# A change to a kernel

A Trainium2 kernel in Tile for eight cores. Each change is traced through the code before it is run; then its result is given, and at the end why.

## The inputs

From the reference program:

~~~python
kernel_name = 'mk_macaron_d1_jaxref_r8_70bdfe'
~~~

The reference program's inputs, by name, type and shape, before any split over the cores:

~~~text
L0_attn_x: bfloat16 [8, 512, 128]
L0_attn_wq: bfloat16 [128, 128]
L0_attn_wk: bfloat16 [128, 128]
L0_attn_wv: bfloat16 [128, 128]
L0_attn_wo: bfloat16 [128, 128]
L0_attn_norm1_w: bfloat16 [128]
L0_attn_norm2_w: bfloat16 [128]
L0_attn_w1: bfloat16 [512, 128]
L0_attn_w2: bfloat16 [128, 512]
L0_attn_w3: bfloat16 [512, 128]
L0_ffn_w1_w: bfloat16 [512, 128]
L0_ffn_w1_s: bfloat16 [512]
L0_ffn_w2_w: bfloat16 [512, 128]
L0_ffn_w2_s: bfloat16 [512]
L0_ffn_h1_w: bfloat16 [512, 512]
L0_ffn_h1_s: bfloat16 [512]
L0_ffn_h2_w: bfloat16 [512, 512]
L0_ffn_h2_s: bfloat16 [512]
L0_ffn_w3_w: bfloat16 [128, 512]
L0_ffn_w3_s: bfloat16 [128]
~~~

## The kernel

This version passes the check below. Lines that stand in the diff are not repeated here, as marked.

~~~python
from contextlib import ExitStack
import ml_dtypes
import numpy as np
import concourse.bass as bass
from concourse import mybir
F32 = mybir.dt.float32
BF = mybir.dt.bfloat16
I32 = mybir.dt.int32
ACT = mybir.ActivationFunctionType
ALU = mybir.AluOpType
AX = mybir.AxisListType
PSUM = bass.MemoryType.PSUM
ET = mybir.EngineType
EPS = 1e-5
RANKS = ("core_a", "core_b", "hbm")
# ... lines 16 to 22 stand in the diff
    pos = np.arange(512, dtype=np.float64)
    ang = pos[None, :] / np.power(10000.0, 2.0 * (dk // 2) / 8.0)[:, None]
    cos = np.cos(ang)
    sin = np.sin(ang) * np.where(dk % 2 == 0, -1.0, 1.0)[:, None]
    jm = ((p // 8) % 4)[:, None] == np.repeat(np.arange(4), 256)[None, :]
    return np.concatenate([cos, sin, jm], axis=1).astype(np.float32).astype(ml_dtypes.bfloat16)
def kernel(tc, ins, outs):
    nc = tc.nc
    I = {k[3:]: v[tuple(slice(None) for _ in v.shape)] for k, v in ins.items()}
    out = outs[0][:, :, :]
    ctab_d = nc.inline_tensor(_const_table(), name="ctab")
    with tc.tile_pool(name="sb", bufs=1) as sb, tc.tile_pool(name="wk", bufs=3) as wk, tc.tile_pool(
        name="pp", bufs=14
    ) as pp, ExitStack() as stack:
        P = {}
        def psum_phase(i, m):
            stack.close()
            P["m"] = m
            P["ps"] = stack.enter_context(tc.tile_pool(name=f"ps{i}", bufs=2, space=PSUM, reuse_waits="tile"))
        def s_tile(name):
# ... lines 43 to 49 stand in the diff
        def load_rows(name, key, eng):
            t = sb.tile([128, 4, I[key].shape[1]], BF, name=name)
# ... lines 52 to 58 stand in the diff
        nc.vector.memset(dum[:], 0.0)
        ident = sb.tile([128, 128], BF, name="ident")
        nc.gpsimd.memset(ident[:], 1.0)
        nc.gpsimd.affine_select(out=ident[:], in_=ident[:], compare_op=ALU.is_equal, fill=0.0, base=0, pattern=[[1, 128]], channel_multiplier=-1)
# ... lines 63 to 112 stand in the diff
            nc.scalar.copy(o, i)
        def transposes(blocks, name):
            pt = m_tile([128, len(blocks), 128], name, BF)
            for i, b in enumerate(blocks):
                nc.tensor.transpose(pt[:, i, :], in_=b, identity=ident[:])
            return pt
        def stats(src, name):
            T = len(src)
            st = wk.tile([128, T, 6], F32, name="st" + name, tag="st")
            mv = wk.tile([128, T, 2], F32, name="mv" + name, tag="mv")
            for i, s in enumerate(src):
                nc.vector.bn_stats(st[:, i, :], s)
                nc.vector.bn_aggr(mv[:, i, :], st[:, i, :])
            return mv
        def rsqrt(src_ap, n, name):
            r = wk.tile([128, n], F32, name="r" + name, tag="rs")
            nc.gpsimd.tensor_tensor(r[:], src_ap, neghalf[:, 0:n], op=ALU.pow)
            return r
        def to_T(xn, n, dst, evac):
            pt = transposes([xn[:, i, :] for i in range(n)], "ptT")
            evac(dst, pt[:].rearrange("p a b -> p (a b)"))
        def layernorm_T(src, n, name, dst, evac):
            mv = stats(src, name)
            ve = wk.tile([128, n], F32, name="ve" + name, tag="ve")
            nc.vector.tensor_scalar(ve[:], mv[:, :, 1], EPS, None, op0=ALU.add)
            r = rsqrt(ve[:], n, name)
            xn = wk.tile([128, n, 128], BF, name="xn" + name, tag="xn")
            for i in range(n):
                nc.vector.tensor_scalar(xn[:, i, :], src[i], mv[:, i, 0:1], r[:, i : i + 1], op0=ALU.subtract, op1=ALU.mult)
            to_T(xn, n, dst, evac)
        def gate_mm(wa, wb, xT, W, c0, cols, tag, name):
            nch = cols // W
# ... lines 145 to 151 stand in the diff
        def gate_silu(p, dst, W, c0, cols, name):
            sl = wk.tile([128, cols], BF, name="sl" + name, tag="sl")
            nc.scalar.activation(sl[:], p[:, 0, :], ACT.Silu)
            nc.vector.tensor_tensor(flat(dst[:, c0 : c0 + cols // W, :]), p[:, 1, :], sl[:], op=ALU.mult)
        def gate_tanh(p, dst, W, c0, cols, name):
            th = wk.tile([128, cols], F32, name="th" + name, tag="th")
            nc.scalar.activation(th[:], p[:, 0, :], ACT.Tanh, scale=0.5)
            u = wk.tile([128, cols], F32, name="u" + name, tag="u")
            nc.vector.scalar_tensor_tensor(u[:], th[:], 1.0, p[:, 0, :], op0=ALU.add, op1=ALU.mult)
            nc.vector.scalar_tensor_tensor(flat(dst[:, c0 : c0 + cols // W, :]), u[:], 0.5, p[:, 1, :], op0=ALU.mult, op1=ALU.mult)
        def hid_mm(wT, src, W, c0, name):
# ... lines 163 to 169 stand in the diff
        def down(a, wT, n, name):
# ... lines 171 to 177 stand in the diff
            ve = wk.tile([128, n], F32, name="ve" + name, tag="ve")
            nc.vector.tensor_scalar(ve[:], mv[:, :, 1], EPS, None, op0=ALU.add)
            return mv, rsqrt(ve[:], n, name)
        def ln_apply(src, n, mv, r, name):
            xn = wk.tile([128, n, 128], BF, name="xn" + name, tag="xn")
# ... lines 183 to 199 stand in the diff
        a1 = [sb.tile([128, 4, 256], BF, name=f"a1{g}") for g in range(2)]
        a2 = [sb.tile([128, 4, 256], BF, name=f"a2{g}") for g in range(2)]
        zz = [sb.tile([128, 2, 128], F32, name=f"zz{g}") for g in range(2)]
        hT = [sb.tile([128, 256], BF, name=f"hT{g}") for g in range(2)]
        qm = sb.tile([128, 4, 512], BF, name="qm")
        qk = [sb.tile([128, 2, 256], BF, name=f"qk{g}") for g in range(2)]
        mx = sb.tile([128, 2, 2], F32, name="mx")
        cn = sb.tile([128, 4, 16, 8], BF, name="cn")
        cxt, prs, sc, dmp = {}, {}, {}, {}
# ... lines 209 to 251 stand in the diff
            s = s_tile("sc")
            for gi in range(2):
                r0 = 32 * (2 * gp + gi)
                nc.tensor.matmul(
                    s[:, gi, :],
                    lhsT=qk[kb // 2][r0 : r0 + 32, 1, (kb % 2) * 128 : (kb % 2) * 128 + 128],
                    rhs=qm[r0 : r0 + 32, :, qb * 128 : qb * 128 + 128],
                    start=True,
                    stop=True,
                    tile_position=(r0, 0),
                )
            return s
        def expo(qb, gp, kb, s):
            pr = pp.tile([128, 2, 512], BF, name="pr", tag="pr")
            nc.scalar.activation(pr[:], s[:], ACT.Exp, scale=SCALE)
            if kb == qb:
                v = pr[:].rearrange("p g (n w) -> p (g n) w", w=128)
                nc.gpsimd.affine_select(out=v, in_=v, compare_op=ALU.is_ge, fill=0.0, base=0, pattern=[[0, 8], [1, 128]], channel_multiplier=-1)
            prs[(qb, gp, kb)] = pr
        def av(qb, gp):
            if gp == 0:
                cxt[qb] = P["ps"].tile([128, 16, 9], F32, name="cx", tag="cx", bufs=1)
            for gi in range(2):
                for j in range(4):
                    h = 4 * (2 * gp + gi) + j
                    for kb in range(qb + 1):
                        nc.tensor.matmul(cxt[qb][:, h, :], lhsT=prs[(qb, gp, kb)][:, gi, j * 128 : j * 128 + 128], rhs=vaug[:, kb, h, :], start=(kb == 0), stop=(kb == qb))
        def normalise(qb):
            cx = cxt[qb]
            rc = wk.tile([128, 16, 1], F32, name="rc", tag="rc")
            nc.vector.reciprocal(rc[:], cx[:, :, 8:9])
            nc.vector.tensor_tensor(cn[:, qb], cx[:, :, 0:8], rc[:].to_broadcast([128, 16, 8]), op=ALU.mult)
        class Grp:
            pass
        grp = []
        for gi, tl in enumerate([(0, 1), (2,), (3,)]):
            G = Grp()
            G.tl, G.n, G.W, G.name = tl, len(tl), 128 * len(tl), f"g{gi}"
            for nm, shape, dt in (
                ("y", [128, G.n, 128], F32),
                ("zx", [128, G.n, 128], F32),
                ("x2", [128, G.n, 128], F32),
                ("yT", [128, G.W], BF),
                ("f", [128, 4, G.W], BF),
                ("xT", [128, G.W], BF),
                ("h0", [128, 4, G.W], BF),
                ("a1", [128, 4, G.W], BF),
                ("a2", [128, 4, G.W], BF),
                ("x3", [128, G.n, 128], BF),
                ("every", [128, 8, G.W], BF),
            ):
                setattr(G, nm, sb.tile(shape, dt, name=nm + G.name))
            G.xh = x1[tl[0] // 2][:, tl[0] % 2 : tl[0] % 2 + G.n, :]
            G.zh = zz[tl[0] // 2][:, tl[0] % 2 : tl[0] % 2 + G.n, :]
            grp.append(G)
        def gated(G, wa, wb, xT, dst, cols, name):
            prev = None
            for c0 in range(0, 4, cols // G.W):
                p = gate_mm(wa, wb, xT, G.W, c0, cols, "m", name)
                if prev is not None:
                    gate_tanh(prev[0], dst, G.W, prev[1], cols, name)
                prev = (p, c0)
                yield
            gate_tanh(prev[0], dst, G.W, prev[1], cols, name)
            yield
        def post1(G, cols, evac):
            n, tl = G.n, G.tl
            pt = transposes([cn[:, t].rearrange("p h d -> p (h d)") for t in tl], "ptc")
            cT = wk.tile([128, n, 128], BF, name="cT", tag="cT")
            evac(cT[:], pt[:])
# ... lines 322 to 328 stand in the diff
            nc.vector.tensor_tensor(ms[:], mv[:, :, 0], mv[:, :, 0], op=ALU.mult)
            nc.vector.scalar_tensor_tensor(ms[:], mv[:, :, 1], EPS, ms[:], op0=ALU.add, op1=ALU.add)
            r = rsqrt(ms[:], n, "c" + G.name)
            nc.gpsimd.tensor_tensor(G.zx[:], G.xh, G.y[:], op=ALU.add)
            yield
            hn = wk.tile([128, n, 128], BF, name="hm", tag="xn")
            for i in range(n):
                nc.vector.tensor_scalar(hn[:, i, :], G.y[:, i, :], r[:, i : i + 1], None, op0=ALU.mult)
            yield
            to_T(hn, n, G.yT[:], evac)
            yield
            yield from gated(G, g1T, g3T, G.yT[:], G.f, cols, "s" + G.name)
            pd = down(G.f, g2T, n, "e" + G.name)
            nc.vector.tensor_tensor(G.x2[:], pd[:], G.zx[:], op=ALU.add)
            x2 = [G.x2[:, i, :] for i in range(n)]
            mv, r = ln_stats(x2, n, "d" + G.name)
            yield
            xn = ln_apply(x2, n, mv, r, "d" + G.name)
# ... lines 347 to 353 stand in the diff
                for c0 in range(0, 4, nch):
                    p = hid_mm(wT, src, G.W, c0, nm + G.name)
                    hid_act(p, dst, G.W, c0)
                    yield
            pd = down(G.a2, w3T, G.n, "k" + G.name)
            nc.vector.tensor_tensor(G.x3[:], pd[:], G.x2[:], op=ALU.add)
            yield
# ... lines 361 to 469 stand in the diff
        def step_bg():
            for g in list(bg):
                try:
                    next(g)
# ... lines 474 to 500 stand in the diff
        first = True
        while bg:
            step_bg()
            next(p3)
        preload(ACT.Gelu)
        rest = post2(grp[0]), post2(grp[1])
        live = [p3, *rest]
        def chain(*gs):
            for g in gs:
                yield from g
        others = chain(*rest)
        alive = True
        for _ in p3:
            next(others, None)
        for _ in others:
            pass
        for _ in post2(grp[2]):
            pass
        stack2.close()
        with tc.collective(replica_groups=[list(range(8))], shared_outs=[G.every[:] for G in grp], sems=3) as cc:
            for G, sem in zip(grp, cc.sems):
                cc.remote_dma_broadcast_einops(G.every[:], G.x3[:].rearrange("p t d -> p (t d)"), remote_sem=sem, repeat="R p f -> S p R f")
            for G, sem in zip(grp, cc.sems):
                cc.wait_inc(sem, 16, acquire=[G.every[:]])
        for G, eng in zip(grp, (nc.sync, nc.sync, nc.sync)):
            for i, t in enumerate(G.tl):
                eng.dma_start(
                    out=out[:, 128 * t : 128 * t + 128, :].rearrange("b p d -> p b d"),
                    in_=G.every[:, :, i * 128 : i * 128 + 128],
                )
~~~

## The check

Each version is built for the chip and then run in the instruction-level simulator with its race detector on. The run must end, and the outputs must be finite and agree with the reference within bounds. A version can fail by a data race, a semaphore race, a deadlock, NaN or inf, wrong values, a read of memory that it has not written, or a refusal by the build. The simulator fills memory that was never written with NaN and refuses most reads of bytes that still belong to an earlier tile. Tile gives a tile its slot at its first write; tiles of one tag take their slots in the order in which the code first writes them, while other ready work may be reordered; a deadlock over slots is found when the kernel is built.

## Change 1, to the kernel above

~~~diff
--- before.py
+++ after.py
@@ -16,7 +16,13 @@
 SCALE = float(1.0 / np.sqrt(8.0))
 SAFE = 40.0
 def input_shard_spec():
-    return {"L0_attn_x": (RANKS, None, None)}
+    rows = (RANKS, None)
+    spec = {"L0_attn_x": (RANKS, None, None)}
+    for k in ("attn_wq", "attn_wk", "attn_wv", "attn_wo", "attn_w1", "attn_w2", "attn_w3", "ffn_h1_w", "ffn_h2_w", "ffn_w3_w"):
+        spec["L0_" + k] = rows
+    for k in ("ffn_h1_s", "ffn_h2_s", "ffn_w3_s"):
+        spec["L0_" + k] = (RANKS,)
+    return spec
 def _const_table():
     p = np.arange(128)
     dk = p % 8
@@ -43,7 +49,7 @@
             return P["ps"].tile([128, 2, 512], F32, name=name, tag="s", bufs=2)
         def m_tile(shape, name, dt=F32):
             return P["ps"].tile(shape, dt, name=name, tag="m", bufs=P["m"])
-        psum_phase(1, 4)
+        psum_phase(1, 3)
         xb = sb.tile([128, 4, 128], BF, name="xb")
         def load_x(g, eng):
             eng.dma_start(out=xb[:, 2 * g : 2 * g + 2, :], in_=I["attn_x"][0, 256 * g : 256 * g + 256].rearrange("(t p) d -> p t d", p=128))
@@ -52,7 +58,7 @@
             eng.dma_start(out=t[:], in_=I[key].rearrange("(p c) d -> p c d", c=4))
             return t
         def load_vec(name, key, c, eng):
-            t = sb.tile([128, c], BF, name=name)
+            t = sb.tile([I[key].shape[0] // c, c], BF, name=name)
             eng.dma_start(out=t[:], in_=I[key].rearrange("(p c) -> p c", c=c))
             return t
         dum = sb.tile([128, 512], BF, name="dum")
@@ -63,50 +69,63 @@
         neghalf = sb.tile([128, 8], F32, name="neghalf")
         nc.gpsimd.memset(neghalf[:], -0.5)
         vaug = sb.tile([128, 4, 16, 9], BF, name="vaug")
+        def load_plain(name, key, eng):
+            t = sb.tile(list(I[key].shape), BF, name=name)
+            eng.dma_start(out=t[:], in_=I[key])
+            return t
         load_x(0, nc.sync)
         fw1 = load_rows("fw1", "ffn_w1_w", nc.scalar)
         s1b = load_vec("s1b", "ffn_w1_s", 4, nc.sync)
-        fw2 = load_rows("fw2", "ffn_w2_w", nc.sync)
+        fw2 = load_rows("fw2", "ffn_w2_w", nc.scalar)
+        fh1 = load_plain("fh1", "ffn_h1_w", nc.sync)
+        t1b = load_vec("t1b", "ffn_h1_s", 1, nc.sync)
         s2b = load_vec("s2b", "ffn_w2_s", 4, nc.scalar)
         load_x(1, nc.sync)
-        fh1 = load_rows("fh1", "ffn_h1_w", nc.sync)
-        t1b = load_vec("t1b", "ffn_h1_s", 4, nc.sync)
-        fh2 = load_rows("fh2", "ffn_h2_w", nc.sync)
-        t2b = load_vec("t2b", "ffn_h2_s", 4, nc.sync)
-        fw3 = sb.tile([128, 512], BF, name="fw3")
-        nc.sync.dma_start(out=fw3[:], in_=I["ffn_w3_w"])
+        fh2 = load_plain("fh2", "ffn_h2_w", nc.sync)
+        t2b = load_vec("t2b", "ffn_h2_s", 1, nc.sync)
+        fw3 = load_plain("fw3", "ffn_w3_w", nc.sync)
         s3b = load_vec("s3b", "ffn_w3_s", 1, nc.sync)
-        n1b = load_vec("n1b", "attn_norm1_w", 1, nc.sync)
-        aw = sb.tile([128, 4, 128], BF, name="aw")
+        aw = sb.tile([16, 4, 128], BF, name="aw")
         for i, k in enumerate(("wq", "wk", "wv", "wo")):
             nc.sync.dma_start(out=aw[:, i, :], in_=I["attn_" + k])
+        n1b = load_vec("n1b", "attn_norm1_w", 1, nc.sync)
+        gw1 = load_plain("gw1", "attn_w1", nc.sync)
+        gw3 = load_plain("gw3", "attn_w3", nc.sync)
+        gw2 = load_plain("gw2", "attn_w2", nc.sync)
+        n2b = load_vec("n2b", "attn_norm2_w", 1, nc.sync)
         ctab = sb.tile([128, 2048], BF, name="ctab_sb")
         nc.sync.dma_start(out=ctab[:], in_=ctab_d[:, :])
         cosT = ctab[:, 0:512]
         sinT = ctab[:, 512:1024]
         jmask = ctab[:, 1024:2048].rearrange("p (j q) -> p j q", j=4)
-        n2b = load_vec("n2b", "attn_norm2_w", 1, nc.sync)
-        gw1 = load_rows("gw1", "attn_w1", nc.sync)
-        gw3 = load_rows("gw3", "attn_w3", nc.sync)
-        gw2 = sb.tile([128, 512], BF, name="gw2")
-        nc.sync.dma_start(out=gw2[:], in_=I["attn_w2"])
-        nf = sb.tile([128, 2], F32, name="nf")
         tiny = sb.tile([128, 2], F32, name="tiny")
         nc.vector.memset(tiny[:], 0.0)
         def preload(fn):
             return nc.scalar.activation(tiny[:, 1:2], tiny[:, 0:1], fn)
-        def after(later, *earlier):
-            for e in earlier:
-                tc.add_manual_dep(later.ins, e.ins.name, mybir.DependencyInfo(mybir.DependencyClass.NoSync, mybir.DependencyReason.DATA), reason="act table order")
         w1T = sb.tile([128, 4, 128], BF, name="w1T")
         w2T = sb.tile([128, 4, 128], BF, name="w2T")
-        h1T = sb.tile([128, 4, 4, 128], BF, name="h1T")
-        h2T = sb.tile([128, 4, 4, 128], BF, name="h2T")
-        w3T = sb.tile([128, 4, 128], BF, name="w3T")
-        awT = sb.tile([128, 6, 128], BF, name="awT")
-        g1T = sb.tile([128, 4, 128], BF, name="g1T")
-        g3T = sb.tile([128, 4, 128], BF, name="g3T")
-        g2T = sb.tile([128, 4, 128], BF, name="g2T")
+        GW = (256, 256, 352)
+        my = [sb.tile([128, n], BF, name=f"my{i}") for i, n in enumerate(GW)]
+        ev = [sb.tile([128, 8, n], BF, name=f"ev{i}") for i, n in enumerate(GW)]
+        def hT_w(i):
+            v = ev[i][:].rearrange("p r (k o) -> p r k o", k=4)
+            return lambda k, c: v[:, 2 * c : 2 * c + 2, k, :]
+        h1T, h2T = hT_w(0), hT_w(1)
+        E3 = ev[2]
+        def w3T(k):
+            return E3[:, :, 16 * k : 16 * k + 16]
+        def g2T(k):
+            return E3[:, :, 80 + 16 * k : 96 + 16 * k]
+        woT = E3[:, :, 64:80]
+        awT = [E3[:, :, 272 + 16 * i : 288 + 16 * i] for i in range(5)]
+        def g1T(c):
+            return E3[:, 2 * c : 2 * c + 2, 144:208]
+        def g3T(c):
+            return E3[:, 2 * c : 2 * c + 2, 208:272]
+        def fw1T(c):
+            return w1T[:, c, :]
+        def fw2T(c):
+            return w2T[:, c, :]
         def dcopy(o, i):
             nc.vector.tensor_copy(o, i)
         def acopy(o, i):
@@ -145,7 +164,7 @@
             p = s_tile("pg" + name) if cols == 512 else m_tile([128, 2, cols], "pg" + name)
             for a, w in enumerate((wa, wb)):
                 for c in range(nch):
-                    nc.tensor.matmul(p[:, a, c * W : c * W + W], lhsT=w[:, c0 + c, :], rhs=xT, start=True, stop=True)
+                    nc.tensor.matmul(p[:, a, c * W : c * W + W], lhsT=w(c0 + c), rhs=xT, start=True, stop=True)
             return p
         def flat(ap):
             return ap.rearrange("p c w -> p (c w)")
@@ -163,7 +182,7 @@
             p = m_tile([128, 512], "ph" + name)
             for c in range(512 // W):
                 for k in range(4):
-                    nc.tensor.matmul(p[:, c * W : c * W + W], lhsT=wT[:, k, c0 + c, :], rhs=src[:, k, :], start=(k == 0), stop=(k == 3))
+                    nc.tensor.matmul(p[:, c * W : c * W + W], lhsT=wT(k, c0 + c), rhs=src[:, k, :], start=(k == 0), stop=(k == 3))
             return p
         def hid_act(p, dst, W, c0):
             nc.scalar.activation(flat(dst[:, c0 : c0 + 512 // W, :]), p[:], ACT.Gelu)
@@ -171,7 +190,7 @@
             p = m_tile([128, n, 128], "pd" + name)
             for t in range(n):
                 for k in range(4):
-                    nc.tensor.matmul(p[:, t, :], lhsT=a[:, k, t * 128 : t * 128 + 128], rhs=wT[:, k, :], start=(k == 0), stop=(k == 3))
+                    nc.tensor.matmul(p[:, t, :], lhsT=a[:, k, t * 128 : t * 128 + 128], rhs=wT(k), start=(k == 0), stop=(k == 3))
             return p
         def ln_stats(src, n, name):
             mv = stats(src, name)
@@ -183,17 +202,6 @@
             for i in range(n):
                 nc.vector.tensor_scalar(xn[:, i, :], src[i], mv[:, i, 0:1], r[:, i : i + 1], op0=ALU.subtract, op1=ALU.mult)
             return xn
-        def prep_scale(w, s, name):
-            ws = sb.tile([128, 4, 512], BF, name="ws_" + name)
-            for c in range(4):
-                nc.vector.tensor_scalar(ws[:, c, :], w[:, c, :], s[:, c : c + 1], None, op0=ALU.mult)
-            return ws[:].rearrange("p c (i k) -> p c k i", k=4)
-        def prep_T(sv, dst, c, ev):
-            pt = m_tile([128, 2, 4, 128], "pth", BF)
-            for cc in range(2):
-                for k in range(4):
-                    nc.tensor.transpose(pt[:, cc, k, :], in_=sv[:, c + cc, k, :], identity=ident[:])
-            ev(dst[:, :, c : c + 2, :], pt[:].rearrange("p c k i -> p k c i"))
         x1 = [sb.tile([128, 2, 128], F32, name=f"x1_{g}") for g in range(2)]
         xT = [sb.tile([128, 256], BF, name=f"xT{g}") for g in range(2)]
         h0 = [sb.tile([128, 4, 256], BF, name=f"h0{g}") for g in range(2)]
@@ -209,43 +217,54 @@
         def filler(n=1):
             for _ in range(n):
                 nc.tensor.matmul(dmp["t"][:], lhsT=dum[:, 0:128], rhs=dum[:], start=True, stop=True)
-        AI = [{}, {}]
-        def ai_stats(g):
-            mv = stats([x1[g][:, i, :] for i in range(2)], f"b{g}")
-            ve = wk.tile([128, 4], F32, name=f"ve2{g}", tag="ve2")
-            nc.vector.tensor_scalar(ve[:, 0:2], mv[:, :, 1], 1.0 + EPS, EPS * EPS, op0=ALU.mult, op1=ALU.add)
-            nc.vector.tensor_scalar(ve[:, 2:4], mv[:, :, 1], EPS, None, op0=ALU.add)
-            AI[g]["mv"] = mv
-            AI[g]["r"] = rsqrt(ve[:, 0:2], 2, f"b{g}")
-            AI[g]["rz"] = rsqrt(ve[:, 2:4], 2, f"bz{g}")
-        def ai_T(g):
-            hn = ln_apply([x1[g][:, i, :] for i in range(2)], 2, AI[g]["mv"], AI[g]["r"], f"hn{g}")
-            to_T(hn, 2, hT[g][:], dcopy)
-        def ai_qkv(g):
-            pa = m_tile([128, 2, 256], "pqk")
-            pb = m_tile([128, 2, 256], "pqks")
-            for i in range(2):
-                nc.tensor.matmul(pa[:, i, :], lhsT=awT[:, i, :], rhs=hT[g][:], start=True, stop=True)
-            for i in range(2):
-                nc.tensor.matmul(pb[:, i, :], lhsT=awT[:, 4 + i, :], rhs=hT[g][:], start=True, stop=True)
-            AI[g]["pa"], AI[g]["pb"] = pa, pb
-        def ai_v(g, ev):
-            pv = m_tile([128, 2, 16, 8], "pv")
-            for t in range(2):
-                nc.tensor.matmul(pv[:, t, :, :], lhsT=hT[g][:, t * 128 : t * 128 + 128], rhs=awT[:, 2, :], start=True, stop=True)
-            ev(vaug[:, 2 * g : 2 * g + 2, :, 0:8], pv[:])
-        def ai_rope(g, lo, w):
+        class Unit:
+            pass
+        def unit(tl):
+            U = Unit()
+            U.n, U.g, U.i0 = len(tl), tl[0] // 2, tl[0] % 2
+            U.lo, U.W, U.tl = 128 * U.i0, 128 * U.n, tl
+            U.x = [x1[U.g][:, U.i0 + i, :] for i in range(U.n)]
+            U.name = f"u{tl[0]}"
+            return U
+        units = [unit((0,)), unit((1,)), unit((2, 3))]
+        def ai_stats(U):
+            U.mv = stats(U.x, "b" + U.name)
+            U.ve = sb.tile([128, 2, U.n], F32, name="ve2" + U.name)
+            nc.vector.tensor_scalar(U.ve[:, 0, :], U.mv[:, :, 1], 1.0 + EPS, EPS * EPS, op0=ALU.mult, op1=ALU.add)
+        def ai_pow(U):
+            U.r = rsqrt(U.ve[:, 0, :], U.n, "b" + U.name)
+        def ai_z(U):
+            nc.vector.tensor_scalar(U.ve[:, 1, :], U.mv[:, :, 1], EPS, None, op0=ALU.add)
+            rz = rsqrt(U.ve[:, 1, :], U.n, "bz" + U.name)
+            yield
+            for i in range(U.n):
+                nc.vector.tensor_scalar(zz[U.g][:, U.i0 + i, :], U.x[i], U.mv[:, i, 0:1], rz[:, i : i + 1], op0=ALU.subtract, op1=ALU.mult)
+            yield
+        def ai_T(U):
+            hn = ln_apply(U.x, U.n, U.mv, U.r, "hn" + U.name)
+            to_T(hn, U.n, hT[U.g][:, U.lo : U.lo + U.W], dcopy)
+        def ai_qkv(U):
+            h = hT[U.g][:, U.lo : U.lo + U.W]
+            U.pa = m_tile([128, 2, U.W], "pqk")
+            U.pb = m_tile([128, 2, U.W], "pqks")
+            for p, o in ((U.pa, 0), (U.pb, 3)):
+                for i in range(2):
+                    nc.tensor.matmul(p[:, i, :], lhsT=awT[o + i], rhs=h, start=True, stop=True)
+        def ai_v(U, ev_):
+            pv = m_tile([128, U.n, 16, 8], "pv")
+            for t in range(U.n):
+                nc.tensor.matmul(pv[:, t, :, :], lhsT=hT[U.g][:, U.lo + t * 128 : U.lo + t * 128 + 128], rhs=awT[2], start=True, stop=True)
+            ev_(vaug[:, U.tl[0] : U.tl[0] + U.n, :, 0:8], pv[:])
+        def ai_rope(U):
+            w = U.W
             t1 = wk.tile([128, 2, w], BF, name="t1", tag="t1")
             t2 = wk.tile([128, 2, w], BF, name="t2", tag="t2")
-            sl = slice(g * 256 + lo, g * 256 + lo + w)
-            ls = slice(lo, lo + w)
-            nc.vector.tensor_tensor(t1[:], AI[g]["pa"][:, :, ls], cosT[:, sl].unsqueeze(1).to_broadcast([128, 2, w]), op=ALU.mult)
-            nc.vector.tensor_tensor(t2[:], AI[g]["pb"][:, :, ls], sinT[:, sl].unsqueeze(1).to_broadcast([128, 2, w]), op=ALU.mult)
-            nc.vector.tensor_tensor(qk[g][:, :, ls], t1[:], t2[:], op=ALU.add)
-            nc.vector.tensor_tensor(qm[:, :, sl], qk[g][:, 0, ls].unsqueeze(1).to_broadcast([128, 4, w]), jmask[:, :, 0:w], op=ALU.mult)
-        def ai_z(g):
-            for i in range(2):
-                nc.vector.tensor_scalar(zz[g][:, i, :], x1[g][:, i, :], AI[g]["mv"][:, i, 0:1], AI[g]["rz"][:, i : i + 1], op0=ALU.subtract, op1=ALU.mult)
+            sl = slice(U.tl[0] * 128, U.tl[0] * 128 + w)
+            ls = slice(U.lo, U.lo + w)
+            nc.vector.tensor_tensor(t1[:], U.pa[:], cosT[:, sl].unsqueeze(1).to_broadcast([128, 2, w]), op=ALU.mult)
+            nc.vector.tensor_tensor(t2[:], U.pb[:], sinT[:, sl].unsqueeze(1).to_broadcast([128, 2, w]), op=ALU.mult)
+            nc.vector.tensor_tensor(qk[U.g][:, :, ls], t1[:], t2[:], op=ALU.add)
+            nc.vector.tensor_tensor(qm[:, :, sl], qk[U.g][:, 0, ls].unsqueeze(1).to_broadcast([128, 4, w]), jmask[:, :, 0:w], op=ALU.mult)
         def ai_max(g):
             nc.vector.tensor_reduce(mx[:, g, :], qk[g][:], axis=AX.X, op=ALU.max, apply_absolute_value=True)
         def scores(qb, gp, kb):
@@ -322,7 +341,7 @@
             yield
             po = m_tile([128, n, 128], "po")
             for i in range(n):
-                nc.tensor.matmul(po[:, i, :], lhsT=cT[:, i, :], rhs=awT[:, 3, :], start=True, stop=True)
+                nc.tensor.matmul(po[:, i, :], lhsT=cT[:, i, :], rhs=woT, start=True, stop=True)
             nc.vector.tensor_tensor(G.y[:], po[:], G.zh, op=ALU.add)
             mv = stats([G.y[:, i, :] for i in range(n)], "c" + G.name)
             ms = wk.tile([128, n], F32, name="ms", tag="ms")
@@ -347,7 +366,7 @@
             yield
             to_T(xn, n, G.xT[:], evac)
             yield
-            yield from gated(G, w1T, w2T, G.xT[:], G.h0, cols, "h" + G.name)
+            yield from gated(G, fw1T, fw2T, G.xT[:], G.h0, cols, "h" + G.name)
         def post2(G):
             nch = 512 // G.W
             for wT, src, dst, nm in ((h1T, G.h0, G.a1, "i"), (h2T, G.a1, G.a2, "j")):
@@ -361,109 +380,125 @@
         stack2 = ExitStack()
         stack2.enter_context(tc.manual_schedule(engines={ET.PE, ET.Activation, ET.DVE, ET.Pool}))
         preload(ACT.Silu)
-        dmp["t"] = s_tile("warm")[:, 0, :]
-        filler(8)
+        dmp["t"] = P["ps"].tile([128, 512], F32, name="dmt", tag="dm", bufs=1)
+        filler(7)
         xs = [[xb[:, 2 * g + i, :] for i in range(2)] for g in range(2)]
-        mv0, r0 = ln_stats(xs[0], 2, "a0")
         wsc = [sb.tile([128, 4, 128], BF, name=f"ws{i}") for i in range(2)]
-        nc.vector.tensor_tensor(wsc[0][:], fw1[:], s1b[:].unsqueeze(2).to_broadcast([128, 4, 128]), op=ALU.mult)
+        fh1s = sb.tile([64, 512], BF, name="fh1s")
+        fh2s = sb.tile([64, 512], BF, name="fh2s")
+        fw3s = sb.tile([16, 512], BF, name="fw3s")
         s2f = sb.tile([128, 4], F32, name="s2f")
-        nc.scalar.copy(s2f[:], s2b[:])
-        for c in range(4):
-            nc.scalar.mul(wsc[1][:, c, :], fw2[:, c, :], s2f[:, c : c + 1])
-        pt1 = transposes([wsc[0][:, c, :] for c in range(4)], "ptw")
-        pt2 = transposes([wsc[1][:, c, :] for c in range(4)], "ptw")
-        xn0 = ln_apply(xs[0], 2, mv0, r0, "a0")
-        acopy(w1T[:], pt1[:])
-        dcopy(w2T[:], pt2[:])
-        to_T(xn0, 2, xT[0][:], acopy)
-        h1s_t = sb.tile([128, 4, 512], BF, name="ws_h1")
-        h1s = h1s_t[:].rearrange("p c (i k) -> p c k i", k=4)
-        def sc_h1(cs):
-            for c in cs:
-                nc.vector.tensor_scalar(h1s_t[:, c, :], fh1[:, c, :], t1b[:, c : c + 1], None, op0=ALU.mult)
-        sc_h1((0, 1))
-        mv1, r1 = ln_stats(xs[1], 2, "a1")
-        nc.gpsimd.memset(vaug[:], 1.0)
-        pA = [gate_mm(w1T, w2T, xT[0][:], 256, c, 512, "s", "a") for c in (0, 2)]
-        prep_T(h1s, h1T, 0, dcopy)
-        gate_silu(pA[0], h0[0], 256, 0, 512, "a")
-        sc_h1((2, 3))
-        gate_silu(pA[1], h0[0], 256, 2, 512, "a")
-        xn1 = ln_apply(xs[1], 2, mv1, r1, "a1")
-        prep_T(h1s, h1T, 2, acopy)
-        to_T(xn1, 2, xT[1][:], dcopy)
-        h2s = prep_scale(fh2, t2b, "h2")
-        pB = [gate_mm(w1T, w2T, xT[1][:], 256, c, 512, "s", "b") for c in (0, 2)]
-        gate_silu(pB[0], h0[1], 256, 0, 512, "b")
-        gate_silu(pB[1], h0[1], 256, 2, 512, "b")
-        preload(ACT.Gelu)
-        for c in (0, 2):
-            p = hid_mm(h1T, h0[0], 256, c, "b0")
-            hid_act(p, a1[0], 256, c)
-        prep_T(h2s, h2T, 0, dcopy)
-        prep_T(h2s, h2T, 2, dcopy)
-        p = hid_mm(h1T, h0[1], 256, 0, "b1")
-        hid_act(p, a1[1], 256, 0)
-        fw3s = sb.tile([128, 512], BF, name="fw3s")
-        nc.vector.tensor_scalar(fw3s[:], fw3[:], s3b[:], 0.5, op0=ALU.mult, op1=ALU.mult)
-        nc.vector.tensor_copy(nf[:, 0:1], n1b[:])
-        nc.vector.tensor_copy(nf[:, 1:2], n2b[:])
+        def small_T(pt, o, blk):
+            n = blk.shape[0]
+            nc.tensor.transpose(pt[:, o : o + n], in_=blk, identity=ident[0:n, 0:n])
+        with tc.collective(replica_groups=[list(range(8))], shared_outs=[e[:] for e in ev], sems=3) as cc:
+            def send(i):
+                cc.remote_dma_broadcast_einops(ev[i][:], my[i][:], remote_sem=cc.sems[i], repeat="R p f -> S p R f")
+                cc.wait_inc(cc.sems[i], 16, acquire=[ev[i][:]])
+            mv0, r0 = ln_stats(xs[0], 2, "a0")
+            nc.vector.tensor_scalar(fh1s[:], fh1[:], t1b[:], None, op0=ALU.mult)
+            nc.vector.tensor_tensor(wsc[0][:], fw1[:], s1b[:].unsqueeze(2).to_broadcast([128, 4, 128]), op=ALU.mult)
+            nc.scalar.copy(s2f[:], s2b[:])
+            for c in range(3):
+                nc.scalar.mul(wsc[1][:, c, :], fw2[:, c, :], s2f[:, c : c + 1])
+            nc.vector.tensor_scalar(wsc[1][:, 3, :], fw2[:, 3, :], s2f[:, 3:4], None, op0=ALU.mult)
+            pth = m_tile([128, 256], "pth1", BF)
+            for k in range(4):
+                small_T(pth, 64 * k, fh1s[:].rearrange("p (i k) -> p k i", k=4)[:, k, :])
+            pt1 = transposes([wsc[0][:, c, :] for c in range(4)], "ptw")
+            dcopy(my[0][:], pth[:])
+            send(0)
+            acopy(w1T[:], pt1[:])
+            pt2 = transposes([wsc[1][:, c, :] for c in range(4)], "ptw")
+            xn0 = ln_apply(xs[0], 2, mv0, r0, "a0")
+            dcopy(w2T[:], pt2[:])
+            to_T(xn0, 2, xT[0][:], acopy)
+            nc.vector.tensor_scalar(fh2s[:], fh2[:], t2b[:], None, op0=ALU.mult)
+            mv1, r1 = ln_stats(xs[1], 2, "a1")
+            pth = m_tile([128, 256], "pth2", BF)
+            for k in range(4):
+                small_T(pth, 64 * k, fh2s[:, 128 * k : 128 * k + 128])
+            dcopy(my[1][:], pth[:])
+            send(1)
+            nc.gpsimd.memset(vaug[:], 1.0)
+            pA = [gate_mm(fw1T, fw2T, xT[0][:], 256, c, 512, "s", "a") for c in (0, 2)]
+            xn1 = ln_apply(xs[1], 2, mv1, r1, "a1")
+            gate_silu(pA[0], h0[0], 256, 0, 512, "a")
+            to_T(xn1, 2, xT[1][:], dcopy)
+            gate_silu(pA[1], h0[0], 256, 2, 512, "a")
+            pB = [gate_mm(fw1T, fw2T, xT[1][:], 256, c, 512, "s", "b") for c in (0, 2)]
+            nc.vector.tensor_scalar(fw3s[:], fw3[:], s3b[:], 0.5, op0=ALU.mult, op1=ALU.mult)
+            p3 = m_tile([128, 320], "pth3", BF)
+            for k in range(4):
+                small_T(p3, 16 * k, fw3s[:, 128 * k : 128 * k + 128])
+                small_T(p3, 80 + 16 * k, gw2[:, 128 * k : 128 * k + 128])
+            small_T(p3, 64, aw[:, 3, :])
+            small_T(p3, 144, gw1[:])
+            small_T(p3, 208, gw3[:])
+            for i in range(3):
+                small_T(p3, 272 + 16 * i, aw[:, i, :])
+            dcopy(my[2][:, 0:144], p3[:, 0:144])
+            nc.vector.tensor_scalar(my[2][:, 144:272], p3[:, 144:272], n2b[:], None, op0=ALU.mult)
+            nc.vector.tensor_scalar(my[2][:, 272:320], p3[:, 272:320], n1b[:], None, op0=ALU.mult)
+            for t in range(2):
+                nc.vector.tensor_copy(
+                    my[2][:, 320:352].rearrange("p (m t) -> p m t", t=2)[:, :, t],
+                    my[2][:, 272:304].rearrange("p (m t) -> p m t", t=2)[:, :, 1 - t],
+                )
+            send(2)
+            gate_silu(pB[0], h0[1], 256, 0, 512, "b")
+            gate_silu(pB[1], h0[1], 256, 2, 512, "b")
+            preload(ACT.Gelu)
+            for g in range(2):
+                for c in (0, 2):
+                    p = hid_mm(h1T, h0[g], 256, c, f"b{g}")
+                    hid_act(p, a1[g], 256, c)
         for c in (0, 2):
             p = hid_mm(h2T, a1[0], 256, c, "c0")
             hid_act(p, a2[0], 256, c)
-        fw3v = fw3s[:].rearrange("p (i k) -> p k i", k=4)
-        pt = transposes([fw3v[:, k, :] for k in range(4)], "ptw3")
-        dcopy(w3T[:], pt[:])
-        p = hid_mm(h1T, h0[1], 256, 2, "b1")
-        hid_act(p, a1[1], 256, 2)
+        p = hid_mm(h2T, a1[1], 256, 0, "c1")
+        hid_act(p, a2[1], 256, 0)
         pd = down(a2[0], w3T, 2, "d0")
-        nc.vector.tensor_tensor(x1[0][:], pd[:], xb[:, 0:2, :], op=ALU.add)
-        ai_stats(0)
-        pt = transposes([aw[:, i, :] for i in range(4)], "ptaw")
-        nc.vector.tensor_scalar(awT[:, 0:3, :], pt[:, 0:3, :], nf[:, 0:1], None, op0=ALU.mult)
-        nc.vector.tensor_copy(awT[:, 3, :], pt[:, 3, :])
-        sw_o = awT[:, 4:6, :].rearrange("p a (m t) -> p a m t", t=2)
-        sw_i = awT[:, 0:2, :].rearrange("p a (m t) -> p a m t", t=2)
-        for t in range(2):
-            nc.gpsimd.tensor_copy(sw_o[:, :, :, t], sw_i[:, :, :, 1 - t])
-        p0 = hid_mm(h2T, a1[1], 256, 0, "c1")
-        hid_act(p0, a2[1], 256, 0)
-        p1 = hid_mm(h2T, a1[1], 256, 2, "c1")
-        hid_act(p1, a2[1], 256, 2)
+        for i in range(2):
+            nc.vector.tensor_tensor(x1[0][:, i, :], pd[:, i, :], xb[:, i, :], op=ALU.add)
+            ai_stats(units[i])
+            ai_pow(units[i])
+        p = hid_mm(h2T, a1[1], 256, 2, "c1")
+        hid_act(p, a2[1], 256, 2)
         preload(ACT.Exp)
-        ai_T(0)
-        ai_qkv(0)
-        pd = down(a2[1], w3T, 2, "d1")
-        ai_rope(0, 0, 128)
-        ai_v(0, acopy)
-        nc.vector.tensor_tensor(x1[1][:], pd[:], xb[:, 2:4, :], op=ALU.add)
-        ai_rope(0, 128, 128)
-        ai_stats(1)
+        filler(2)
+        ai_T(units[0])
+        filler(1)
+        ai_qkv(units[0])
+        pdB = down(a2[1], w3T, 2, "d1")
+        ai_rope(units[0])
+        ai_T(units[1])
+        ai_v(units[0], acopy)
+        ai_qkv(units[1])
+        filler(2)
+        ai_v(units[1], acopy)
+        ai_rope(units[1])
+        nc.vector.tensor_tensor(x1[1][:], pdB[:], xb[:, 2:4, :], op=ALU.add)
+        ai_stats(units[2])
         psum_phase(2, 2)
         dmp["t"] = P["ps"].tile([128, 512], F32, name="dmt", tag="dm", bufs=1)
         work = [(qb, gp, kb) for qb in range(4) for gp in range(2) for kb in [qb, *range(qb)]]
         def side_b():
-            ai_T(1)
-            yield
-            ai_qkv(1)
-            yield
-            ai_rope(1, 0, 256)
-            yield
-            ai_v(1, dcopy)
-            yield
-            ai_z(0)
-            ai_z(1)
-            yield
-            for wt, dst in ((gw1, g1T), (gw3, g3T)):
-                pt = transposes([wt[:, c, :] for c in range(4)], "ptg")
-                nc.vector.tensor_scalar(dst[:], pt[:], nf[:, 1:2], None, op0=ALU.mult)
-                yield
-            g2v = gw2[:].rearrange("p (i k) -> p k i", k=4)
-            pt = transposes([g2v[:, k, :] for k in range(4)], "ptg2")
-            dcopy(g2T[:], pt[:])
-            yield
+            U = units[2]
+            ai_pow(U)
+            yield
+            ai_T(U)
+            yield
+            ai_qkv(U)
+            yield
+            ai_rope(U)
+            yield
+            ai_v(U, dcopy)
+            yield
+            for U in units:
+                yield from ai_z(U)
             ai_max(0)
+            yield
             ai_max(1)
             yield
         bg = [side_b()]
@@ -474,27 +509,31 @@
                 except StopIteration:
                     bg.remove(g)
         pend = []
+        LAG = 2
+        def flush_av():
+            q_, g_, _ = pend.pop(0)
+            av(q_, g_)
+            if g_ == 1:
+                normalise(q_)
+                for G in grp[:-1]:
+                    if G.tl[-1] == q_:
+                        bg.append(post1(G, 256, dcopy))
         sc[0] = scores(*work[0])
         sc[1] = scores(*work[1])
         for i, (qb, gp, kb) in enumerate(work):
             expo(qb, gp, kb, sc.pop(i))
-            if i >= 2:
+            if i >= 1:
                 step_bg()
-            if pend and i - pend[0][2] >= 1:
-                q_, g_, _ = pend.pop(0)
-                av(q_, g_)
-                if g_ == 1:
-                    normalise(q_)
-                    for G in grp[:-1]:
-                        if G.tl[-1] == q_:
-                            bg.append(post1(G, 256, dcopy))
+            if pend and i - pend[0][2] >= LAG:
+                flush_av()
             filler(1)
             if i + 2 < len(work):
                 sc[i + 2] = scores(*work[i + 2])
             if i + 1 == len(work) or work[i + 1][:2] != (qb, gp):
                 pend.append((qb, gp, i))
-        for q_, g_, _ in pend:
-            av(q_, g_)
+        while pend[:-1]:
+            flush_av()
+        av(*pend[0][:2])
         normalise(3)
         psum_phase(3, 4)
         p3 = post1(grp[2], 512, acopy)
~~~

### Trace

1. The hunks in the diff's order.
   - `input_shard_spec`: ten matrices and three scale vectors become row shards over eight ranks.
   - `psum_phase(1, 3)`: tag `m` goes from 4 to 3 banks in phase 1.
   - Loads: `load_vec` takes its partition count from the shard, `load_plain` is new, `aw` becomes [16,4,128].
   - Weights: `my`/`ev` tiles of 256, 256 and 352 columns, with views as functions of chunk.
   - `gate_mm`, `hid_mm`, `down`: weights become calls.
   - `prep_scale`, `prep_T` removed; `AI` dicts become three `Unit` objects.
   - Main body: bank `dm` added, a first collective with three sends around the phase 1 compute.
   - `side_b`, `LAG = 2`, `flush_av`: a new interleave.

2. Shard shapes. `fh1` is [64,512], `t1b` [64,1], `fw3` and `gw2` [16,512], `s3b` [16,1], `gw1` and `gw3` [64,128], each `aw` slice [16,128]. `s1b` still divides 512 by 4 to give [128,4]. Every `tensor_scalar` pairs 64 with 64 or 16 with 16 partitions, all starting at partition 0.

3. Do the hidden units still line up? `fw1` comes through `"(p c) d -> p c d"`, so `h0[p,c]` holds unit 4p+c. The h1 transpose takes `"p (i k) -> p k i"`, so block k, partition i is input 4i+k, which matches. The h1 output for chunk c is ranks 2c and 2c+1 with 64 rows each, unit 128c+p, natural order. h2 reads `fh2s[:, 128 * k : 128 * k + 128]`, natural; w3 likewise. `g1T(c)` gives natural units and `g2T` contracts naturally. The orders agree.

4. Columns of `my[2]`: w3 at 0:64, wo 64:80, g2 80:144, g1 144:208, g3 208:272, q/k/v 272:320, swapped q/k 320:352. Transposes fill 0:320 of `p3` exactly; the copies cover 0:144, 144:272 (n2), 272:320 (n1); two strided copies fill 320:352. wo is left unscaled, as before. `awT[3]` is 320:336 and `ai_qkv` uses o=3. No column is sent unwritten.

5. Operand legality. `small_T` multiplies an [n,128] block by `ident[0:n, 0:n]`, giving [128,n] bf16 with even counts at even offsets. The Trainium skill's PSUM page says such transposes place each element correctly when each pair is an aligned word; offsets 16k, 64k, 80+16k qualify. They never accumulate, so sharing a bank is harmless. Weights as [128,2,64] or [128,8,16] are partition-first strided patterns; `scores` already uses a 3-D rhs against a 2-D output. A 3-D `lhsT` is new, but it is the same kind of access pattern with 128 columns. The bf16 `n2b[:]` pointer beside a PSUM tensor is legal: the Trainium skill's VectorE page lets a [P,1] scalar keep its own dtype.

6. PSUM banks in phase 1: `s` is 2 tiles of 4 KiB, 4 banks; `m` 3; `dm` 1; total 8. Phase 2: 4 + 2 + `cx` 1 + `dm` 1 = 8. Phase 3: 4 + 4 = 8. All fit.

7. Is three `m` slots enough before phase 2? The order is ptT0, pa0, pb0, pdB, ptT1, pv0, pa1, pb1, pv1. At pdB the slots hold pa0, pb0, pdB. `ai_rope(units[0])` frees two. ptT1 and pv0 are freed by `dcopy` and `acopy`. Then pdB, pa1 and pb1 are live, since pdB is read only by the `x1[1]` add after `ai_rope(units[1])`. pv1 is a fourth tile, so its first write waits.

8. Does that wait close a cycle? PE holds at pv1. DVE goes on to `ai_rope(units[1])`, which reads pa1 and pb1, both written earlier on PE. It needs nothing from pv1, frees two slots, and pv1 proceeds. A strict ring would put pa1 on pdB's slot and stall, since pdB's reader follows the rope on DVE; but slots are taken from a free pool, and ptT1's is free by then. It closes, though with no slack.

9. The collective. `send(i)` has its own `cc.sems[i]`, its own `my[i]` and `ev[i]`, and waits for 16, the count the final collective uses with the same broadcast. Each send precedes its wait in code on every core; `my[0]` needs only loads, DVE and PE work that precedes it. Pool work behind a wait (`r1`'s pow) is not needed by that send. `my` tiles are never rewritten. Readers of `ev` come after `acquire=[ev[i][:]]`. How the later collective obtains its own semaphores is not printed.

10. `side_b` by trips, with `step_bg` from i=1: pow at 1, T at 2, qkv at 3, rope at 4, v at 5. `scores(*work[6])`, (2,0,2), is traced at i=4 after that trip's `step_bg`, so `qk[1]` and `qm` for unit 2 are already written. `av(2,0)` flushes at i=10, after v.

11. z: unit 0 at 6 and 7, unit 1 at 8 and 9, unit 2 at 10 and 11. Work (1,1) ends at i=5 and flushes at 7, so `post1(grp[0])` first steps at 8 and reads `G.zh` at 9. `side_b` stands first in `bg`, so unit 1's `zz` is written in the same trip, before it. Group 1 flushes at 13 and reads `zz[1]` at 15; written at 11.

12. `mv` has 3 buffers and all three units hold one. The next `mv` is group 0's at i=9, after unit 0's last read at 7. The following ones come after units 1 and 2 are read, by 9 and 11. `rs`: unit r values are consumed in `ai_T`; at i=8 to 10 come bz1, c, bz2, at most two pending. No slot is needed by its own predecessor's reader.

13. `cx` has one buffer: av(0,0) at 2, normalise at 3; 5 and 7; 10 and 13; 17 and after the loop. `pend` then holds only (3,1,19), so `av(*pend[0][:2])` is complete. `pr` has 14 buffers; trip 14 reuses trip 0, read at 2.

14. Phase change: group 1 gates at 18 and 19, leaving its second `m` tile unread when `psum_phase(3, 4)` closes pool 2. Group 0 steps next and writes a new tile on PE; group 1's `gate_tanh` is then ACT and DVE work independent of it. With `reuse_waits="tile"` a new tile on that bank waits for that read, and the read waits for nothing later. No cycle and no overwritten data.

15. Removed names: `nf`, `after`, `prep_T`, `ai_*(g)` have no printed user left. `p3` is first a tile, then rebound to the generator after its last use.

16. Weighing: no fault was followed to a failure. The riskiest points are the fourth `m` tile of step 7, closed by `ai_rope(units[1])` needing only pa1 and pb1, and reads of `ev`, closed by `cc.wait_inc(cc.sems[i], 16, acquire=[ev[i][:]])`. A collective wrapped round scheduled compute leaves some build risk. The forecast is a pass.

Verdict before the run: it passes the check (chance of passing: 77 in 100).

### Result

The version was refused by the build.

~~~text
AssertionError: matmul: the stationary operand (lhsT) lowers to [[2048, 128], [256, 2], [1, 64]], which must be a [K, M] pattern with exactly one free dimension (got 3 dims including the partition dim); slice or rearrange lhsT so its free dims merge (the compiler back end: "RHS AP can only have one free dimension")
~~~

## Trying a fix

The message refuses a stationary operand of [[2048, 128], [256, 2], [1, 64]]: partitions, two ranks of `ev[0]` (8 * 256 = 2048 elements per row), 64 columns. That is the `lhsT` which `hid_mm` gets from the new view `v[:, 2 * c : 2 * c + 2, k, :]`. A rank step of 256 cannot merge with 64 columns of step 1. The same slip stands in `h2T`, in `g1T` and `g3T` ([352, 2], [1, 64]) and in the q/k entries of `awT` ([352, 8], [1, 16]). A repair must give one constant step across ranks. 64 * 4 = 256 and 16 * 22 = 352, so interleaving the blocks before the send gives steps 4 and 22. Sixteen columns per rank rule out per-rank matmuls for q/k. Hidden units of g1 and g3 become 4m+c, so g2's transposes take step 4.

~~~diff
--- before.py
+++ after.py
@@ -109,18 +109,18 @@
         ev = [sb.tile([128, 8, n], BF, name=f"ev{i}") for i, n in enumerate(GW)]
         def hT_w(i):
-            v = ev[i][:].rearrange("p r (k o) -> p r k o", k=4)
-            return lambda k, c: v[:, 2 * c : 2 * c + 2, k, :]
+            v = ev[i][:].rearrange("p r f -> p (r f)").rearrange("p (m k) -> p k m", k=4)
+            return lambda k, c: v[:, k, 128 * c : 128 * c + 128]
         h1T, h2T = hT_w(0), hT_w(1)
-        E3 = ev[2]
+        E3 = ev[2][:].rearrange("p r f -> p (r f)").rearrange("p (m q) -> p q m", q=22)
         def w3T(k):
-            return E3[:, :, 16 * k : 16 * k + 16]
+            return E3[:, k, :]
         def g2T(k):
-            return E3[:, :, 80 + 16 * k : 96 + 16 * k]
-        woT = E3[:, :, 64:80]
-        awT = [E3[:, :, 272 + 16 * i : 288 + 16 * i] for i in range(5)]
+            return E3[:, 5 + k, :]
+        woT = E3[:, 4, :]
+        awT = [E3[:, 17 + i, :] for i in range(5)]
         def g1T(c):
-            return E3[:, 2 * c : 2 * c + 2, 144:208]
+            return E3[:, 9 + c, :]
         def g3T(c):
-            return E3[:, 2 * c : 2 * c + 2, 208:272]
+            return E3[:, 13 + c, :]
         def fw1T(c):
             return w1T[:, c, :]
@@ -407,5 +407,5 @@
                 small_T(pth, 64 * k, fh1s[:].rearrange("p (i k) -> p k i", k=4)[:, k, :])
             pt1 = transposes([wsc[0][:, c, :] for c in range(4)], "ptw")
-            dcopy(my[0][:], pth[:])
+            dcopy(my[0][:].rearrange("p (o k) -> p k o", k=4), pth[:].rearrange("p (k o) -> p k o", k=4))
             send(0)
             acopy(w1T[:], pt1[:])
@@ -419,5 +419,5 @@
             for k in range(4):
                 small_T(pth, 64 * k, fh2s[:, 128 * k : 128 * k + 128])
-            dcopy(my[1][:], pth[:])
+            dcopy(my[1][:].rearrange("p (o k) -> p k o", k=4), pth[:].rearrange("p (k o) -> p k o", k=4))
             send(1)
             nc.gpsimd.memset(vaug[:], 1.0)
@@ -432,5 +432,5 @@
             for k in range(4):
                 small_T(p3, 16 * k, fw3s[:, 128 * k : 128 * k + 128])
-                small_T(p3, 80 + 16 * k, gw2[:, 128 * k : 128 * k + 128])
+                small_T(p3, 80 + 16 * k, gw2[:].rearrange("p (i k) -> p k i", k=4)[:, k, :])
             small_T(p3, 64, aw[:, 3, :])
             small_T(p3, 144, gw1[:])
@@ -438,11 +438,14 @@
             for i in range(3):
                 small_T(p3, 272 + 16 * i, aw[:, i, :])
-            dcopy(my[2][:, 0:144], p3[:, 0:144])
-            nc.vector.tensor_scalar(my[2][:, 144:272], p3[:, 144:272], n2b[:], None, op0=ALU.mult)
-            nc.vector.tensor_scalar(my[2][:, 272:320], p3[:, 272:320], n1b[:], None, op0=ALU.mult)
+            m2 = my[2][:].rearrange("p (o q) -> p q o", q=22)
+            q3 = p3[:].rearrange("p (q o) -> p q o", o=16)
+            dcopy(m2[:, 0:9, :], q3[:, 0:9, :])
+            for a in range(2):
+                nc.vector.tensor_scalar(m2[:, 9 + 4 * a : 13 + 4 * a, :], p3[:, 144 + 64 * a : 208 + 64 * a].rearrange("p (o k) -> p k o", k=4), n2b[:], None, op0=ALU.mult)
+            nc.vector.tensor_scalar(m2[:, 17:20, :], q3[:, 17:20, :], n1b[:], None, op0=ALU.mult)
             for t in range(2):
                 nc.vector.tensor_copy(
-                    my[2][:, 320:352].rearrange("p (m t) -> p m t", t=2)[:, :, t],
-                    my[2][:, 272:304].rearrange("p (m t) -> p m t", t=2)[:, :, 1 - t],
+                    m2[:, 20:22, :].rearrange("p q (m t) -> p q m t", t=2)[:, :, :, t],
+                    m2[:, 17:19, :].rearrange("p q (m t) -> p q m t", t=2)[:, :, :, 1 - t],
                 )
             send(2)
~~~

Every stationary view of gathered weights is now [row, 128], [step, 128] with step 4 or 22, one free dimension. The sends stay contiguous, the 22 blocks of 16 fill all 352 columns, and no tile grows. New risk lies in the unit order: g1 and g3 put unit 4m+c at partition m of chunk c, and g2 contracts unit 4i+k, which agrees. The refusal came before any simulation, so a race or slot deadlock may still hide behind it. Chance of passing: 66 in 100.

The patched version passed the check.

The run confirms that views with one free dimension are accepted and that the permuted units of g1, g3 and g2 agree; it was not made on a chip. The patch cures the fault for the check and keeps all three sends; the evacuations and gathered reads become strided. "A repair must give one constant step across ranks" is too strong: for `h1T`, `h2T`, `g1T` and `g3T`, one matmul per rank could also do.

## Why change 1 failed

The deciding rule comes from the message: outside the DoubleRow modes, a stationary operand has exactly one free dimension after adjacent dims merge; the two here would merge only where the outer step equals the inner step times the inner count. Before the change the weights lay in local tiles such as `h1T` of [128, 4, 4, 128], where `wT[:, k, c0 + c, :]` is a plain run. `w3T`, `g2T`, `woT` and `awT[2]` are moving operands, outside that rule.

On a chip. The build refuses this version, so no program exists and nothing reaches a chip.

The trace in hindsight. Step 5 went wrong: "A 3-D `lhsT` is new, but it is the same kind of access pattern with 128 columns." It carried the `rhs` of `scores` over to the stationary operand. That `rhs` is the moving operand; the `lhsT` in the same call is a plain slice with one free dim, as is `w[:, c0 + c, :]` in the passing kernel. Nothing that the step cites supports equating the two. Writing out the steps of `v[:, 2 * c : 2 * c + 2, k, :]` would have shown a pattern with no precedent among the printed stationary operands.

Step 9 is also off in speaking of Pool work "behind a wait": `cc.wait_inc` as called here holds no engine; later accesses to the acquired `ev[i]` wait. Its claim that `my[0]` needs only loads, DVE and PE work leaves out `ident`, which Pool fills with `memset` and `affine_select` earlier in the code; those wait for no send. Step 15 counts every `ai_*(g)` among the removed names, but `ai_max(g)` stays and `side_b` calls it. Step 2's "Every `tensor_scalar`" is too wide, though harmless: those that scale by `n1b`, `n2b` and `s2f` pair 128 with 128 partitions.

The `m`-slot suspicion of step 7 did close: the patched version keeps that order of tiles and passes.

To carry over. When weights become views of a gathered buffer, write out each matmul operand's steps and counts by role: the build requires the `lhsT` free dims to merge into one, and a multi-dim `rhs` elsewhere says nothing about that.
